# A change to a kernel

A Trainium2 kernel in raw Bass. Each change is traced through the code before it is run; then its result is given, and at the end why.

## The inputs

From the reference program:

~~~python
kernel_name = 'mk_macaron_d1_jaxref_r4_230e6f'
~~~

The reference program's inputs, by name, type and shape:

~~~text
L0_attn_X: float32 [1, 4096, 256]
L0_attn_Wq: float32 [256, 256]
L0_attn_Wk: float32 [256, 256]
L0_attn_Wv: float32 [256, 256]
L0_attn_Wo: float32 [256, 256]
L0_attn_We: float32 [32, 256]
L0_ffn_w_gate: float32 [704, 256]
L0_ffn_w_up: float32 [704, 256]
L0_ffn_w_down: float32 [256, 704]
~~~

## The kernel

This version passes the check below. Parts that the changes do not touch are left out, as marked.

~~~python
from contextlib import ExitStack, contextmanager
import numpy as np
import concourse.bass as bass
from concourse import mybir
F32 = mybir.dt.float32
F32R = mybir.dt.float32r
I32 = mybir.dt.int32
ALU = mybir.AluOpType
ACT = mybir.ActivationFunctionType
AX = mybir.AxisListType
P = 128
T = 4096
TT = T // P
D = 256
KD = D // P
H = 16
DK = D // H
DE = D // 8
I = 704
HI = I // 2
IP = 768
KI = IP // P
BLK = 16
QB = 512
NQB = T // QB
KT = T // P
QT = QB // P
KB = T // 512
STEPS = H * NQB
EPS = 1e-5
SCALE = DK ** -0.5
ABOVE = 1.0 - 2.0 ** -22
class Chain:
    def __init__(self, eng, sem):
        self.eng, self.sem, self.base, self.n = eng, sem, 0, 0
    def step(self, ins):
        self.n += 1
        ins.then_inc(self.sem, 1)
    def settle(self):
        if not is_first(self.base) or self.n:
            self.eng.wait_ge(self.sem, self.base + self.n)
    def __call__(self, ins):
        self.step(ins)
        self.settle()
    @contextmanager
    def counting(self, t, first, last, per):
        start = self.base + self.n
        self.base, self.n = start + (t - first) * per, 0
        yield
        assert self.n % per == 0, (self.n, per)
        self.base, self.n = start + (last - first) * per, 0
def is_first(t):
# ... lines 53 to 58 stand in the diff
    with eng.Fori(2, count - 2, 2) as b:
        for n in range(2):
            body(b + n, n)
    for b in range(count - 2, count):
        body(b, b % 2)
def has_next(b):
    return not isinstance(b, int) or b + 1 < NQB
def blocks_of(ap):
    return ap.rearrange("p (b i) -> p b i", i=BLK)
def spread(ap, nb):
    return ap.unsqueeze(2).to_broadcast([ap.shape[0], nb, BLK])
class Quant:
    def __init__(self, src, nb, small, xn, step):
        self.src, self.nb, self.xn, self.step = src, nb, xn, step
        self.amax, self.scale, self.inv = small[:, 0, :], small[:, 1, :], small[:, 2, :]
QUANT_STEPS = 6
def quant_front(dve, quants):
    for q, chain in quants:
        chain.settle()
        chain.step(dve.tensor_reduce(q.amax, blocks_of(q.src), AX.X, ALU.max, apply_absolute_value=True))
    for q, chain in quants:
        chain.settle()
        chain.step(dve.tensor_scalar(q.scale, q.amax, 1.0 / 6.0, 1e-12, ALU.mult, ALU.max))
    for q, chain in quants:
        chain.settle()
        chain.step(dve.reciprocal(q.inv, q.scale))
    for q, chain in quants:
        chain.settle()
        chain.step(dve.tensor_scalar(q.inv, q.inv, ABOVE, None, ALU.mult))
    for q, chain in quants:
        chain.settle()
        chain.step(dve.tensor_tensor(blocks_of(q.xn), blocks_of(q.src), spread(q.inv, q.nb), ALU.mult))
    for q, chain in quants:
        chain.settle()
        chain.step(dve.tensor_scalar(q.step.bitcast(I32), q.xn.bitcast(I32), 0x7F800000, None, ALU.bitwise_and))
    last = []
    for q, chain in quants:
        chain.settle()
        last.append(dve.tensor_scalar(q.step, q.step, 1.0, 1.5 * 2.0 ** 22, ALU.max, ALU.mult))
    return last
def quant_back(pool, chain, q, dst, free=None):
    chain(pool.tensor_tensor(q.xn, q.xn, q.step, ALU.add))
    chain(pool.tensor_tensor(q.xn, q.xn, q.step, ALU.subtract))
    if free is not None:
        pool.wait_ge(*free)
    return pool.tensor_tensor(blocks_of(dst), blocks_of(q.xn), spread(q.scale, q.nb), ALU.mult)
def three_products(pe, out, w_hi, w_lo, m_hi, m_lo, start, stop):
    pe.matmul(out, w_hi, m_hi, start=start, stop=False)
    pe.matmul(out, w_hi, m_lo, start=False, stop=False)
    return pe.matmul(out, w_lo, m_hi, start=False, stop=stop)
def weights_phase(nc, sem, weights, ident, sel, x_all, x_in, stats, out_w, dram, w_saved):
    wg, wu, wd, wq, wk, wv, wo, we = weights
    with ExitStack() as ctx:
        sb = lambda name, shape, dt=F32: ctx.enter_context(nc.sbuf_tensor(name, shape, dt))
        RP = 88
        RT = I // RP
        raw = [sb("raw_gate", [RP, RT * D]), sb("raw_up", [RP, RT * D]), sb("raw_down", [P, KD * IP])]
        xn = [sb(f"w_xn{n}", [P, RT * D]) for n in range(3)]
        step = [sb(f"w_step{n}", [P, RT * D]) for n in range(3)]
        raw_attn = [sb(f"raw_attn{n}", [P, KD, D]) for n in range(4)]
        raw_e = sb("raw_e", [DE, D])
        nbm = RT * D // BLK
        small = [sb(f"w_small{n}", [P, 3, nbm]) for n in range(3)]
        quants = []
        for m in range(3):
            rows, nb = raw[m].shape[0], raw[m].shape[1] // BLK
            quants.append(Quant(raw[m][:, :], nb, small[m][0:rows, :, 0:nb], xn[m][0:rows, 0:nb * BLK], step[m][0:rows, 0:nb * BLK]))
# ... lines 126 to 132 left out
        for m, (hi, lo, at) in enumerate([(out_w["gu_hi"], out_w["gu_lo"], 0), (out_w["gu_hi"], out_w["gu_lo"], I)]):
            for k in range(KD):
                turns = [(raw[m][:, t * D + k * P:t * D + (k + 1) * P], RP, t // 4, (t % 4) * RP) for t in range(RT)]
                cols = slice(at, at + I)
                units.append((("ffn", m), turns, lambda q: q[:, 0:2, 0:HI],
                              hi[:, k, cols].rearrange("p (a b) -> p a b", a=2), lo[:, k, cols].rearrange("p (a b) -> p a b", a=2)))
        for k in range(0, KI, 4):
            n = min(4, KI - k)
            turns = [(raw[2][:, r * IP + (k + j) * P:r * IP + (k + j + 1) * P], P, j // 2, (j % 2) * D + r * P)
                     for j in range(n) for r in range(KD)]
            units.append((("ffn", 2), turns, lambda q, n=n: q[:, 0:n // 2, :],
                          out_w["d_hi"][:, k:k + n, :].rearrange("p (a b) c -> p a (b c)", b=2),
                          out_w["d_lo"][:, k:k + n, :].rearrange("p (a b) c -> p a (b c)", b=2)))
        for m, name in enumerate(["q", "k", "v", "o"]):
            turns = [(raw_attn[m][:, r, k * P:(k + 1) * P], P, 0, k * D + r * P) for k in range(KD) for r in range(KD)]
            units.append((("attn", 3 + m), turns, lambda q: q[:, 0, :],
                          out_w[name + "_hi"].rearrange("p a b -> p (a b)"), out_w[name + "_lo"].rearrange("p a b -> p (a b)")))
        turns = [(raw_e[:, k * P:(k + 1) * P], DE, 0, k * DE) for k in range(KD)]
        units.append((("attn", 7), turns, lambda q: q[:, 0, 0:KD * DE].rearrange("p (a b) -> p a b", a=KD),
                      out_w["e_hi"][:, :, 0:DE], out_w["e_lo"][:, :, 0:DE]))
        units = units[6:] + units[0:2] + units[4:6] + units[2:4]
        with nc.Block() as block:
            @block.sync
            def _(sp):
                sp.dma_start(raw[0][:, :].rearrange("p (t d) -> p t d", d=D), wg.rearrange("(t p) d -> p t d", p=RP)).then_inc(w_loaded[0], 16)
                sp.dma_start(raw[1][:, :].rearrange("p (t d) -> p t d", d=D), wu.rearrange("(t p) d -> p t d", p=RP)).then_inc(w_loaded[1], 16)
                sp.dma_start(raw[2][:, :].rearrange("p (r i) -> p r i", r=KD)[:, :, 0:I], wd.rearrange("(r p) i -> p r i", p=P)).then_inc(w_loaded[2], 16)
# ... lines 160 to 163 left out
                for c in range(X_LOADS):
                    tiles = slice(c * TT // X_LOADS, (c + 1) * TT // X_LOADS)
# ... lines 166 to 171 left out
            def _(pool):
                pool.memset(raw[2][:, :].rearrange("p (r i) -> p r i", r=KD)[:, :, I:IP], 0.0).then_inc(pad_ready, 1)
                for name in ("e_hi", "e_lo"):
                    pool.memset(out_w[name][:, :, DE:P].bitcast(F32), 0.0).then_inc(pad_ready, 1)
                pool.memset(ident[:, :], 0.0).then_inc(ident_ready, 1)
                pool.memset(sel[:, :], 0.0).then_inc(ident_ready, 1)
                pool.wait_ge(ident_ready, 2)
                pool.affine_select(out=ident[:, :], in_=ident[:, :], compare_op=ALU.not_equal, fill=1.0,
# ... lines 180 to 184 left out
                chain = Chain(pool, w_pool)
                for m in range(2):
                    pool.wait_ge(w_front, m + 1)
                    quant_back(pool, chain, quants[m], raw[m][:, :]).then_inc(w_back, 1)
            @block.vector
            def _(dve):
                chain = Chain(dve, w_chain)
                for m in range(3):
# ... lines 193 to 195 left out
                    quant_front(dve, [(quants[m], chain)])[0].then_inc(w_front, 1)
                dve.wait_ge(w_front, 3)
                quant_back(dve, Chain(dve, w_dve_back), quants[2], raw[2][:, :]).then_inc(w_dve_back, 1)
                stats_before = {5: (0, 1), 7: (2, 3)}
                for u, (_, _, view, hi, lo) in enumerate(units):
                    for c in stats_before.get(u, ()):
                        dve.wait_ge(x_loaded[c], 16)
                        for t in range(c * TT // X_LOADS, (c + 1) * TT // X_LOADS):
                            dve.bn_stats(stats[:, t, :], x_all[:, t, :]).then_inc(x_stats, 1)
                    dve.wait_ge(w_hi_ready, u + 1)
                    dve.tensor_tensor(lo, view(ps[u % 4]), hi.bitcast(F32), ALU.subtract).then_inc(w_lo_ready, 1)
                dve.wait_ge(x_stats, TT)
            @block.tensor
            def _(pe):
                pe.wait_ge(ident_ready, 3)
                for u, ((kind, m), turns, *_) in enumerate(units):
                    if kind == "ffn" and m == 2:
                        pe.wait_ge(w_dve_back, 3)
                    elif kind == "ffn":
                        pe.wait_ge(w_back, m + 1)
                    else:
                        pe.wait_ge(w_loaded[m], 16)
                    if u >= 4:
                        pe.wait_ge(w_lo_ready, u - 3)
                    for src, rows, bank, col in turns:
                        last = pe.transpose(ps[u % 4][:, bank, col:col + rows], src, ident[0:rows, 0:rows])
                    last.then_inc(w_turned, 1)
            @block.scalar
            def _(act):
                for u, (_, _, view, hi, lo) in enumerate(units):
                    act.wait_ge(w_turned, u + 1)
                    act.activation(hi, view(ps[u % 4]), ACT.Copy).then_inc(w_hi_ready, 1)
def norm_scales(dve, link, norm, var_ready, root_ready):
    stats, mean, var, tmp, rstd, root = norm
    me, mo = stats[:, :, 1], stats[:, :, 4]
    link(dve.tensor_tensor(mean, me, mo, ALU.add))
    link(dve.tensor_scalar(mean, mean, 0.5, None, ALU.mult))
    link(dve.tensor_tensor(tmp, me, mo, ALU.subtract))
    link(dve.tensor_tensor(tmp, tmp, tmp, ALU.mult))
    link(dve.tensor_tensor(var, stats[:, :, 2], stats[:, :, 5], ALU.add))
    link(dve.tensor_scalar(var, var, 1.0 / D, EPS, ALU.mult, ALU.add))
    dve.scalar_tensor_tensor(out=var, in0=tmp, scalar=0.25, in1=var, op0=ALU.mult, op1=ALU.add).then_inc(var_ready, 1)
    dve.wait_ge(var_ready, 1)
    dve.wait_ge(root_ready, 1)
    link(dve.reciprocal(rstd, root))
    link(dve.tensor_tensor(tmp, rstd, rstd, ALU.mult))
# ... lines 242 to 275 stand in the diff
                for chain, per in chains:
# ... lines 277 to 283 stand in the diff
            def _(sp):
                if out is not None:
                    ov = out.rearrange("a (t p) d -> (a t) p d", p=P)
                    with sp.Fori(0, TT) as t:
                        sp.wait_ge(x_done, t + 1)
                        sp.dma_start(ov[t], x_all[:, t, :]).then_inc(stored, 16)
                    sp.wait_ge(stored, 16 * TT)
                else:
                    sp.wait_ge(x_done, TT)
                    sp.wait_ge(*w_saved)
# ... lines 294 to 329 stand in the diff
                    if not is_first(t):
                        dve.wait_ge(dn_ready, t)
                    dve.tensor_tensor(three(ht_lo), ht_view, three(ht_hi).bitcast(F32), ALU.subtract).then_inc(hlo_ready, 1)
                def residual(t):
                    dve.wait_ge(dn_ready, t + 1)
                    dve.scalar_tensor_tensor(out=x_all[:, t, :], in0=y_ps[:, 0:D], scalar=0.5, in1=x_all[:, t, :],
                                             op0=ALU.mult, op1=ALU.add).then_inc(x_done, 1)
# ... lines 337 to 375 stand in the diff
            def _(act):
                act.wait_ge(var_ready, 1)
                act.activation(root, var, ACT.Sqrt).then_inc(root_ready, 1)
                def x_norm(t, n):
                    if not is_first(t):
                        act.wait_ge(xh_ready, t)
# ... lines 382 to 389 stand in the diff
                        act.wait_ge(gu_ready, t)
                    act.activation(xt_hi[:, :, :].rearrange("p a b -> p (a b)"), xt_ps[:, 0:D], ACT.Copy).then_inc(xhi_ready, 1)
                def silu(t):
                    act.wait_ge(gu_ready, t + 1)
                    if not is_first(t):
                        act.wait_ge(h_ready, t)
                    act.activation(sg[:, :].rearrange("p (a b) -> p a b", a=2), g_ps[:, 0:2, 0:HI], ACT.Silu).then_inc(sg_ready, 1)
                def h_hi(t):
                    act.wait_ge(ht_ready, t + 1)
                    if not is_first(t):
# ... lines 400 to 428 stand in the diff
                    if not is_first(t):
                        pe.wait_ge(h_ready, t)
                    for j in range(4):
                        cols = slice(j * HI, (j + 1) * HI)
                        for k in range(KD):
# ... lines 434 to 445 stand in the diff
                    if not is_first(t):
                        pe.wait_ge(x_done, t)
                    for k in range(KI):
# ... lines 449 to 469 stand in the diff
    with ExitStack() as ctx:
        sb = lambda name, shape, dt=F32: ctx.enter_context(nc.sbuf_tensor(name, shape, dt))
        xh = sb("p_xh", [P, QT, D])
        xt_hi, xt_lo = [[sb(f"p_xt_{part}{n}", [P, KD, QB], F32R) for n in range(2)] for part in ("hi", "lo")]
        s_hi, s_lo = [[sb(f"p_s_{part}{n}", [P, 6, QB], F32R) for n in range(2)] for part in ("hi", "lo")]
        xt_ps = ctx.enter_context(nc.psum_tensor("p_xt_ps", [P, KD, QB], F32))
        out_ps = ctx.enter_context(nc.psum_tensor("p_out_ps", [P, 6, 512], F32))
        chain, var_ready, root_ready, rstd_ready = sem("p_chain"), sem("p_var_ready"), sem("p_root_ready"), sem("p_rstd_ready")
        xh_ready, xt_ready, xhi_ready, xlo_ready = sem("p_xh_ready"), sem("p_xt_ready"), sem("p_xhi_ready"), sem("p_xlo_ready")
        out_ready, hi_ready, lo_ready, v_copied = sem("p_out_ready"), sem("p_hi_ready"), sem("p_lo_ready"), sem("p_v_copied")
        saved = [sem(f"p_saved{n}") for n in range(2)]
        PROD = [("q", 0, 0), ("q", P, 1), ("k", 0, 2), ("k", P, 3), ("e", 0, 4)]
        V_BANKS = [5, 1]
        SPLITS = [(0, SCALE, 0), (1, SCALE, 1), (2, 1.0, 2), (3, 1.0, 3), (4, 1.0, 4), (4, 0.1, 5)]
        SPLIT_BY = [1, 2, 3, 4, 6]
        NP, NS = len(PROD) + len(V_BANKS), len(SPLITS)
        SAVES = 14
        NEXT_AFTER = 3
        with nc.Block() as block:
            @block.sync
            def _(sp):
                def body(b, n):
                    cols = slice(b * QB, (b + 1) * QB) if isinstance(b, int) else bass.ds(b * QB, QB)
                    for slot in range(NS):
                        sp.wait_ge(hi_ready, NS * b + slot + 1)
                        sp.wait_ge(lo_ready, NS * b + slot + 1)
                        hi, lo = s_hi[n][:, slot, :].bitcast(F32), s_lo[n][:, slot, :].bitcast(F32)
                        if slot < 4:
                            name, rows = "qk"[slot // 2], slice(slot % 2 * P, (slot % 2 + 1) * P)
                            sp.dma_start(scratch[name + "_hi"][rows, cols], hi).then_inc(saved[n], 16)
                            sp.dma_start(scratch[name + "_lo"][rows, cols], lo).then_inc(saved[n], 16)
                        else:
                            dst, parts = (scratch["c_key"], (hi, lo, hi)) if slot == 4 else (scratch["c_query"], (hi, hi, lo))
                            for i, part in enumerate(parts):
                                sp.dma_start(dst[i * DE:(i + 1) * DE, cols], part[0:DE, :]).then_inc(saved[n], 16)
# ... lines 505 to 508 left out
            def _(dve):
                link = Chain(dve, chain)
                norm_scales(dve, link, norm, var_ready, root_ready).then_inc(rstd_ready, 1)
                dve.wait_ge(rstd_ready, 1)
                def x_norm(b):
                    if not is_first(b):
                        dve.wait_ge(xt_ready, b)
                    for j in range(QT):
                        t = b * QT + j
                        last = dve.tensor_scalar(xh[:, j, :], x_all[:, t, :], mean[:, bass.ds(t, 1)], rstd[:, bass.ds(t, 1)],
                                                 ALU.subtract, ALU.mult)
                    last.then_inc(xh_ready, 1)
                def x_lo(b, n):
                    dve.wait_ge(xhi_ready, b + 1)
                    dve.tensor_tensor(xt_lo[n][:, :, :], xt_ps[:, :, :], xt_hi[n][:, :, :].bitcast(F32), ALU.subtract).then_inc(xlo_ready, 1)
                def body(b, n):
                    if not isinstance(b, int) or b >= 2:
                        dve.wait_ge(saved[n], 8 * SAVES * (b - n))
                    for i, (bank, scale, slot) in enumerate(SPLITS):
                        if i == NEXT_AFTER - 1 and has_next(b):
                            x_norm(b + 1)
# ... lines 530 to 532 left out
                        dve.scalar_tensor_tensor(out=s_lo[n][:, slot, :], in0=out_ps[:, bank, :], scalar=scale, in1=s_hi[n][:, slot, :].bitcast(F32),
                                                 op0=ALU.mult, op1=ALU.subtract).then_inc(lo_ready, 1)
                x_norm(0)
# ... lines 536 to 538 left out
            def _(act):
                act.wait_ge(var_ready, 1)
                act.activation(root, var, ACT.Sqrt).then_inc(root_ready, 1)
                def x_hi(b, n):
                    act.wait_ge(xt_ready, b + 1)
                    if not isinstance(b, int) or b >= 2:
                        act.wait_ge(out_ready, NP * (b - 1))
                    act.activation(xt_hi[n][:, :, :], xt_ps[:, :, :], ACT.Copy).then_inc(xhi_ready, 1)
                def body(b, n):
                    if not isinstance(b, int) or b >= 2:
                        act.wait_ge(saved[n], 8 * SAVES * (b - n))
                    for i, (bank, scale, slot) in enumerate(SPLITS):
# ... lines 551 to 555 left out
                        act.activation(s_hi[n][:, slot, :], out_ps[:, bank, :], ACT.Copy, scale=scale).then_inc(hi_ready, 1)
                    for v, bank in enumerate(V_BANKS):
                        act.wait_ge(out_ready, NP * b + len(PROD) + 1 + v)
                        for i in range(2):
                            last = act.activation(v_all[:, :, b * QT + 2 * v + i, :],
                                                  out_ps[:, bank, i * D:(i + 1) * D].rearrange("p (h i) -> p h i", h=H), ACT.Copy)
# ... lines 562 to 565 left out
            def _(pe):
                def turn(b):
                    pe.wait_ge(xh_ready, b + 1)
                    if not is_first(b):
                        pe.wait_ge(xlo_ready, b)
                    for k in range(KD):
                        for j in range(QT):
                            last = pe.transpose(xt_ps[:, k, j * P:(j + 1) * P], xh[:, j, k * P:(k + 1) * P], ident[:, :])
                    last.then_inc(xt_ready, 1)
                def body(b, n):
                    pe.wait_ge(xlo_ready, b + 1)
                    for name, col, bank in PROD:
                        if bank == NEXT_AFTER and has_next(b):
                            turn(b + 1)
                        if not is_first(b):
# ... lines 581 to 583 left out
                        cols = slice(col, col + P)
                        for k in range(KD):
                            last = three_products(pe, out_ps[:, bank, :], w[name + "_hi"][:, k, cols], w[name + "_lo"][:, k, cols],
                                                  xt_hi[n][:, k, :], xt_lo[n][:, k, :], k == 0, k == KD - 1)
                        last.then_inc(out_ready, 1)
                    for v, bank in enumerate(V_BANKS):
                        if v == 1:
                            pe.wait_ge(lo_ready, NS * b + SPLIT_BY[bank])
                        for i in range(2):
                            tok = slice((2 * v + i) * P, (2 * v + i + 1) * P)
# ... lines 594 to 611 left out
def attention_phase(nc, sem, sel, v_all, scratch):
    with ExitStack() as ctx:
        sb = lambda name, shape, dt=F32: ctx.enter_context(nc.sbuf_tensor(name, shape, dt))
# ... lines 615 to 629 left out
        filled, v_filled = sem("filled"), sem("v_filled")
# ... lines 631 to 655 left out
        with nc.Block() as block:
# ... lines 657 to 678 left out
            def _(sp):
# ... lines 680 to 683 left out
                def load_keys_b(n, head):
                    for r in range(2):
                        src = scratch["k_hi"][bass.ds(head * DK, DK), :]
                        sp.dma_start(in_blocks(key_b[n][half_rows(r, 0, DK), :]), every_other(src, r)).then_inc(kb_loaded[n], 16)
                def load_keys_a(n, head):
                    for r in range(2):
                        for i, name in enumerate(("k_hi", "k_lo")):
                            src = scratch[name][bass.ds(head * DK, DK), :]
                            sp.dma_start(in_blocks(key_a[n][half_rows(r, i * DK, DK), :]), every_other(src, r)).then_inc(k_loaded[n], 16)
# ... lines 693 to 696 left out
                def load_operand_a(n, buffers, s, loaded):
                    rows, cols = where(s)
                    for r in range(2):
                        for i in range(2):
                            sp.dma_start(buffers[n][half_rows(r, i * DK, DK), :].bitcast(F32), scratch["q_hi"][rows, cols]).then_inc(loaded[n], 16)
                        sp.dma_start(buffers[n][half_rows(r, DE, DE), :].bitcast(F32), scratch["c_query"][0:DE, cols]).then_inc(loaded[n], 16)
                def load_queries(n, s):
                    load_operand_a(n, query_a, s, q_loaded)
                    rows, cols = where(s)
                    for r in range(2):
                        sp.dma_start(query_c[n][half_rows(r, 0, HALF), :].bitcast(F32), scratch["c_query"][DE:DE + HALF, cols]).then_inc(q_loaded[n], 16)
                        sp.dma_start(query_b[n][half_rows(r, 0, DK), :].bitcast(F32), scratch["q_lo"][rows, cols]).then_inc(q_loaded[n], 16)
# ... lines 709 to 722 left out
                sp.wait_ge(filled, 2)
                load_queries(0, 0)
                load_keys_a(1, 1)
                for n in range(2):
                    sp.wait_ge(filled, 3 * n + 5)
# ... lines 728 to 771 left out
            def _(pe):
                def max_scores(t, n, keys, idx):
                    if idx == 0:
                        pe.wait_ge(mq_loaded[n], MQ_DMAS * ((t - n) // 2 + 1) if isinstance(t, int) else MQ_DMAS // 2 * (t - n) + MQ_DMAS)
# ... lines 776 to 787 left out
                def scores(s, half, kp, i):
                    cols = slice(i * P, (i + 1) * P)
# ... lines 790 to 853 left out
            def _(act):
                def take_sums(s):
                    act.wait_ge(pv_done, V_LEAD + NG * (s + 1))
                    act.wait_ge(fin_ready, F_LEAD + s)
                    act.activation(ot[:, :], o_ps[:, :], ACT.Copy).then_inc(ot_ready, 1)
                def take_result(s, n, earlier):
                    act.wait_ge(fin_ready, F_LEAD + s + 1)
                    act.wait_ge(stored[n], R_LEAD + STORES * earlier)
                    act.activation(result[n][:, :], o_fin, ACT.Copy).then_inc(result_ready, 1)
# ... lines 863 to 888 left out
            def _(dve):
                def reduce_max(t, n, idx):
# ... lines 891 to 893 left out
                    dve.tensor_reduce(tops[n][:, idx // KB, idx % KB:idx % KB + 1], bank[:, :], AX.X, ALU.max).then_inc(tops_ready, 1)
                def max_rows(t, n):
# ... lines 896 to 898 left out
                    dve.tensor_reduce(neg_max[n][:, :], tops[n][:, :, :], AX.X, ALU.max, negate=True).then_inc(neg_ready, 1)
# ... lines 900 to 914 left out
def output_phase(nc, sem, x_all, norm, w_dram, w, scratch, ffn_dram, ffn_w, ffn_reload):
    stats = norm[0]
    with ExitStack() as ctx:
        sb = lambda name, shape, dt=F32: ctx.enter_context(nc.sbuf_tensor(name, shape, dt))
        sums, inv = sb("o_sums", [P, QB]), sb("o_inv", [P, QB])
        at, scale, at_hi, at_lo = [[sb(f"o_{part}{n}", [P, KD, QB], dt) for n in range(2)]
                                   for part, dt in [("at", F32), ("scale", F32), ("at_hi", F32R), ("at_lo", F32R)]]
        y_ps = [ctx.enter_context(nc.psum_tensor(f"o_y_ps{n}", [P, QT, D], F32)) for n in range(2)]
# ... lines 923 to 927 left out
        with nc.Block() as block:
            @block.sync
            def _(sp):
# ... lines 931 to 937 left out
                def load_scales(b, n):
                    tok = slice(b * QB, (b + 1) * QB) if isinstance(b, int) else bass.ds(b * QB, QB)
                    heads = P // DK
                    for k in range(KD):
                        src = scratch["inv_sums"][k * heads:(k + 1) * heads, tok].unsqueeze(1).to_broadcast([heads, DK, QB])
                        sp.dma_start(scale[n][:, k, :], src).then_inc(loaded[n], 16)
# ... lines 944 to 951 left out
                sp.dma_start(tiled(scratch["inv_sums"]), inv[:, :]).then_inc(inv_saved, 16)
# ... lines 953 to 958 left out
            def _(act):
                def at_top(b, n):
# ... lines 961 to 963 left out
                    act.activation(at_hi[n][:, :, :], at[n][:, :, :], ACT.Copy).then_inc(ahi_ready, 1)
# ... lines 965 to 980 left out
            def _(dve):
                def divide(b, n):
                    dve.wait_ge(loaded[n], LOADS * (b // 2 + 1) if isinstance(b, int) else LOADS // 2 * (b - n) + LOADS)
                    dve.tensor_tensor(at[n][:, :, :], at[n][:, :, :], scale[n][:, :, :], ALU.mult).then_inc(at_ready, 1)
                def split(b, n):
                    dve.wait_ge(ahi_ready, b + 1)
                    dve.tensor_tensor(at_lo[n][:, :, :], at[n][:, :, :], at_hi[n][:, :, :].bitcast(F32), ALU.subtract).then_inc(alo_ready, 1)
                def body(b, n):
# ... lines 989 to 992 left out
                    dve.tensor_tensor(xb, y_ps[n][:, :, :], xb, ALU.add).then_inc(x_done, 1)
# ... lines 994 to 999 left out
                dve.reciprocal(inv[:, :], sums[:, :]).then_inc(inv_ready, 1)
# ... lines 1001 to 1003 left out
                dve.wait_ge(stats_done, TT)
def macaron_kernel(nc, x, wq, wk, wv, wo, we, w_gate, w_up, w_down, out):
    with ExitStack() as ctx:
        sem = lambda name: ctx.enter_context(nc.semaphore(name))
        def sbufs(stack, shapes):
            return {name: stack.enter_context(nc.sbuf_tensor(name, shape, dt)) for name, (shape, dt) in shapes.items()}
# ... lines 1010 to 1013 left out
        scratch = {name: nc.dram_tensor("scratch_" + name, [rows, T], F32, kind="Internal").ap()
# ... lines 1015 to 1018 left out
        x_all, ident, sel = keep["x_all"], keep["ident"], keep["sel"]
        norm = (keep["stats"], *(keep[n][:, :] for n in ("mean", "var", "tmp", "rstd", "root")))
        w_saved, ffn_reload = sem("w_saved"), sem("ffn_reload")
        with ExitStack() as values:
            v_all = values.enter_context(nc.sbuf_tensor("v_all", [P, H, TT, DK], F32))
            with ExitStack() as attn_w:
                w = sbufs(attn_w, ATTN_W)
                with ExitStack() as ffn_w:
                    wf, wo_split = sbufs(ffn_w, FFN_W), sbufs(ffn_w, OUT_W)
                    weights_phase(nc, sem, (w_gate, w_up, w_down, wq, wk, wv, wo, we), ident, sel, x_all, x, keep["stats"],
                                  {**w, **wf, **wo_split}, dram, w_saved)
                    ffn_phase(nc, sem, "_1", x_all, norm, ident, None, wf, None, (w_saved, 16 * len(dram)))
                projection_phase(nc, sem, x_all, norm, ident, w, v_all, scratch)
            attention_phase(nc, sem, sel, v_all, scratch)
        with ExitStack() as result:
# ... lines 1034 to 1037 left out
            ffn_phase(nc, sem, "_2", x_all, norm, ident, (ffn_reload, 16 * len(FFN_W)), {n: wf_2[n + "_2"] for n in FFN_W}, out, None)
INS = ["L0_attn_X", "L0_attn_Wq", "L0_attn_Wk", "L0_attn_Wv", "L0_attn_Wo", "L0_attn_We", "L0_ffn_w_gate", "L0_ffn_w_up", "L0_ffn_w_down"]
def kernel(**inputs):
# ... lines 1041 to 1044 left out
    for name in INS:
        a = np.ascontiguousarray(inputs[name])
        arrays[f"in_{name}"] = a
        args.append(nc.dram_tensor(f"in_{name}", a.shape, mybir.dt.from_np(a.dtype), kind="ExternalInput").ap())
    args.append(nc.dram_tensor("out_x", (1, T, D), F32, kind="ExternalOutput").ap())
    macaron_kernel(nc, *args)
    return run_bass_kernel_spmd(nc, [arrays], core_ids=[0]).results[0]["out_x"]
~~~

## The check

Each version is built for the chip and then run in the instruction-level simulator with its race detector on. The run must end, and the outputs must be finite and agree with the reference within bounds. A version can fail by a data race, a semaphore race, a deadlock, NaN or inf, wrong values, a read of memory that it has not written, or a refusal by the build. The simulator fills memory that was never written with NaN and refuses most reads of bytes that still belong to an earlier tile.

## Change 1, to the kernel above

~~~diff
--- before.py
+++ after.py
@@ -53,6 +53,8 @@
     return isinstance(t, int) and t == 0
 def exists(t):
     return not isinstance(t, int) or 0 <= t < TT
+def t_before(t, end):
+    return not isinstance(t, int) or t < end
 def in_pairs(eng, count, body):
     for b in range(2):
         body(b, b % 2)
@@ -242,34 +244,41 @@
     link(dve.tensor_tensor(tmp, tmp, var, ALU.mult))
     link(dve.tensor_scalar(tmp, tmp, -0.5, 1.5, ALU.mult, ALU.add))
     return dve.tensor_tensor(rstd, rstd, tmp, ALU.mult)
+MAGIC = 1.5 * 2.0 ** 22
+JOINT_STEPS = 4
+X_LEAD = 4
 def ffn_phase(nc, sem, tag, x_all, norm, ident, reload, w, out, w_saved):
     stats, mean, var, tmp, rstd, root = norm
     with ExitStack() as ctx:
         sb = lambda name, shape, dt=F32: ctx.enter_context(nc.sbuf_tensor(name + tag, shape, dt))
         pb = lambda name, shape: ctx.enter_context(nc.psum_tensor(name + tag, shape, F32))
         sm = lambda name: sem(name + tag)
-        NX, NH = D // BLK, I // BLK
-        xc, xh, xq = sb("xc", [P, D]), [sb(f"xh{n}", [P, D]) for n in range(2)], sb("xq", [P, D])
-        h = sb("h", [P, I])
-        hq, sg = sb("hq", [P, IP]), sb("sg", [P, I])
-        x_quant = [Quant(xh[n][:, :], NX, sb(f"x_small{n}", [P, 3, NX]), sb(f"x_xn{n}", [P, D])[:, :], sb(f"x_step{n}", [P, D])[:, :]) for n in range(2)]
-        h_quant = [Quant(h[:, :], NH, sb(f"h_small{n}", [P, 3, NH]), sb(f"h_xn{n}", [P, I])[:, :], sb(f"h_step{n}", [P, I])[:, :]) for n in range(2)]
+        J, JP = D + I, D + IP
+        NX, NJ = D // BLK, (D + I) // BLK
+        xc, sg = sb("xc", [P, D]), sb("sg", [P, I])
+        src, xn, step, dst = [[sb(f"{name}{n}", [P, width]) for n in range(2)] for name, width in [("src", J), ("xn", J), ("step", J), ("dst", JP)]]
+        scale = [sb(f"scale{n}", [P, NJ]) for n in range(2)]
+        around = sb("around", [P, 2])
         xt_hi, xt_lo = sb("xt_hi", [P, KD, P], F32R), sb("xt_lo", [P, KD, P], F32R)
         ht_hi, ht_lo = sb("ht_hi", [P, KI, P], F32R), sb("ht_lo", [P, KI, P], F32R)
         g_ps = pb("g_ps", [P, 4, 512])
         ht_ps = pb("ht_ps", [P, 2, 512])
         xt_ps = pb("xt_ps", [P, 512])
         y_ps = pb("y_ps", [P, 512])
+        amax, inv = [[y_ps[:, D + (2 * n + i) * NJ:D + (2 * n + i + 1) * NJ] for n in range(2)] for i in range(2)]
         ht_view = ht_ps[:, :, 0:3 * P]
         three = lambda a: a[:, :, :].rearrange("p (a b) c -> p a (b c)", a=2)
         stats_ready, var_ready, root_ready, rstd_ready = sm("stats_ready"), sm("var_ready"), sm("root_ready"), sm("rstd_ready")
-        norm_chain, x_chain, h_chain, pool_chain, pad = sm("norm_chain"), sm("x_chain"), sm("h_chain"), sm("pool_chain"), sm("pad")
+        norm_chain, joint_chain, pool_chain, filled = sm("norm_chain"), sm("joint_chain"), sm("pool_chain"), sm("filled")
         centre_ready, xc_ready, xh_ready = sm("centre_ready"), sm("xc_ready"), sm("xh_ready")
-        xn_ready, xq_ready, xt_ready, xhi_ready, xlo_ready = sm("xn_ready"), sm("xq_ready"), sm("xt_ready"), sm("xhi_ready"), sm("xlo_ready")
-        gu_ready, sg_ready, h_ready, hn_ready, hq_ready = sm("gu_ready"), sm("sg_ready"), sm("h_ready"), sm("hn_ready"), sm("hq_ready")
+        power_ready, above_ready, step_ready, q_ready = sm("power_ready"), sm("above_ready"), sm("step_ready"), sm("q_ready")
+        xt_ready, xhi_ready, xlo_ready = sm("xt_ready"), sm("xhi_ready"), sm("xlo_ready")
+        gu_ready, sg_ready, h_ready = sm("gu_ready"), sm("sg_ready"), sm("h_ready")
         ht_ready, hhi_ready, hlo_ready, dn_ready, x_done, stored = sm("ht_ready"), sm("hhi_ready"), sm("hlo_ready"), sm("dn_ready"), sm("x_done"), sm("stored")
+        def blocks_at(t):
+            return (0 if exists(t + X_LEAD) else NX), (NJ if exists(t) else NX)
         def run(eng, rounds, chains=()):
-            first, last = 4, TT - 4
+            first, last = 4, TT - 6
             for t in range(first):
                 rounds(t, t % 2)
             with eng.Fori(first, last, 2) as t, ExitStack() as counts:
@@ -277,7 +286,7 @@
                     counts.enter_context(chain.counting(t, first, last, per))
                 for n in range(2):
                     rounds(t + n, n)
-            for t in range(last, TT + 3):
+            for t in range(last, TT + 4):
                 rounds(t, t % 2)
         with nc.Block() as block:
             @block.sync
@@ -294,36 +303,42 @@
             @block.gpsimd
             def _(pool):
                 chain = Chain(pool, pool_chain)
-                pool.memset(hq[:, I:IP], 0.0).then_inc(pad, 1)
-                def x_back(t, n):
-                    pool.wait_ge(xn_ready, t + 1)
-                    quant_back(pool, chain, x_quant[n], xq[:, :], None if is_first(t) else (xt_ready, t)).then_inc(xq_ready, 1)
-                def h_back(t, n):
-                    pool.wait_ge(hn_ready, t + 1)
-                    quant_back(pool, chain, h_quant[n], hq[:, 0:I], None if is_first(t) else (ht_ready, t)).then_inc(hq_ready, 1)
+                pool.memset(around[:, 0:1], -MAGIC).then_inc(filled, 1)
+                pool.memset(around[:, 1:2], MAGIC).then_inc(filled, 1)
+                for n in range(2):
+                    pool.memset(dst[n][:, J:JP], 0.0).then_inc(filled, 1)
+                def joint_back(t, n):
+                    lo, hi = blocks_at(t)
+                    cols = slice(lo * BLK, hi * BLK)
+                    pool.wait_ge(step_ready, t + X_LEAD + 1)
+                    chain(pool.tensor_tensor(xn[n][:, cols], xn[n][:, cols], step[n][:, cols], ALU.add))
+                    chain(pool.tensor_tensor(xn[n][:, cols], xn[n][:, cols], step[n][:, cols], ALU.subtract))
+                    if exists(t + X_LEAD - 2):
+                        pool.wait_ge(xt_ready, t + X_LEAD - 1)
+                    if exists(t - 2):
+                        pool.wait_ge(ht_ready, t - 1)
+                    pool.tensor_tensor(blocks_of(dst[n][:, cols]), blocks_of(xn[n][:, cols]), spread(scale[n][:, lo:hi], hi - lo), ALU.mult).then_inc(q_ready, 1)
                 def rounds(t, n):
-                    if exists(t + 3):
-                        x_back(t + 3, 1 - n)
                     if exists(t):
-                        h_back(t, n)
-                for t in range(3):
-                    x_back(t, t % 2)
-                run(pool, rounds, [(chain, 4)])
+                        joint_back(t, n)
+                for t in range(-X_LEAD, 0):
+                    joint_back(t, t % 2)
+                run(pool, rounds, [(chain, 2)])
             @block.vector
             def _(dve):
                 norm_scales(dve, Chain(dve, norm_chain), norm, var_ready, root_ready).then_inc(rstd_ready, 1)
                 dve.wait_ge(rstd_ready, 1)
                 dve.tensor_scalar(tmp, mean, -1.0, None, ALU.mult).then_inc(centre_ready, 1)
-                x_steps, h_steps = Chain(dve, x_chain), Chain(dve, h_chain)
+                chain = Chain(dve, joint_chain)
                 def x_lo(t):
                     dve.wait_ge(xhi_ready, t + 1)
                     if not is_first(t):
                         dve.wait_ge(gu_ready, t)
                     dve.tensor_tensor(xt_lo[:, :, :].rearrange("p a b -> p (a b)"), xt_ps[:, 0:D],
                                       xt_hi[:, :, :].rearrange("p a b -> p (a b)").bitcast(F32), ALU.subtract).then_inc(xlo_ready, 1)
-                def hidden(t):
+                def hidden(t, n):
                     dve.wait_ge(sg_ready, t + 1)
-                    dve.tensor_tensor(h[:, :].rearrange("p (a b) -> p a b", a=2), sg[:, :].rearrange("p (a b) -> p a b", a=2),
+                    dve.tensor_tensor(src[n][:, D:J].rearrange("p (a b) -> p a b", a=2), sg[:, :].rearrange("p (a b) -> p a b", a=2),
                                       g_ps[:, 2:4, 0:HI], ALU.mult).then_inc(h_ready, 1)
                 def h_lo(t):
                     dve.wait_ge(hhi_ready, t + 1)
@@ -337,39 +352,38 @@
                 def statistics(t):
                     dve.wait_ge(x_done, t + 1)
                     dve.bn_stats(stats[:, t, :], x_all[:, t, :]).then_inc(stats_ready, 1)
+                def joint_front(t, n):
+                    lo, hi = blocks_at(t)
+                    cols, small = slice(lo * BLK, hi * BLK), slice(lo, hi)
+                    if exists(t + X_LEAD):
+                        dve.wait_ge(xh_ready, t + X_LEAD + 1)
+                    if exists(t):
+                        dve.wait_ge(h_ready, t + 1)
+                    chain(dve.tensor_reduce(amax[n][:, small], blocks_of(src[n][:, cols]), AX.X, ALU.max, apply_absolute_value=True))
+                    if exists(t + X_LEAD - 2):
+                        dve.wait_ge(q_ready, t + X_LEAD - 1)
+                    chain(dve.tensor_scalar(scale[n][:, small], amax[n][:, small], 1.0 / 6.0, 1e-12, ALU.mult, ALU.max))
+                    chain(dve.reciprocal(inv[n][:, small], scale[n][:, small]))
+                    chain(dve.scalar_tensor_tensor(out=blocks_of(xn[n][:, cols]), in0=spread(inv[n][:, small], hi - lo), scalar=ABOVE,
+                                                   in1=blocks_of(src[n][:, cols]), op0=ALU.mult, op1=ALU.mult))
+                    dve.tensor_scalar(step[n][:, cols].bitcast(I32), xn[n][:, cols].bitcast(I32), 0x7F800000, None, ALU.bitwise_and).then_inc(power_ready, 1)
                 def rounds(t, n):
                     if exists(t):
-                        hidden(t)
+                        hidden(t, n)
                     if exists(t + 1):
                         x_lo(t + 1)
+                    if exists(t - 4):
+                        residual(t - 4)
                     if exists(t - 3):
-                        residual(t - 3)
-                    if exists(t - 2):
-                        h_lo(t - 2)
-                    if exists(t - 3) and out is None:
-                        statistics(t - 3)
-                    quants = []
-                    if exists(t + 3):
-                        dve.wait_ge(xq_ready, t + 2)
-                        dve.wait_ge(xh_ready, t + 4)
-                        quants.append((x_quant[1 - n], x_steps))
+                        h_lo(t - 3)
+                    if exists(t - 4) and out is None:
+                        statistics(t - 4)
                     if exists(t):
-                        if exists(t - 2):
-                            dve.wait_ge(hq_ready, t - 1)
-                        dve.wait_ge(h_ready, t + 1)
-                        quants.append((h_quant[n], h_steps))
-                    last = quant_front(dve, quants)
-                    if exists(t):
-                        last.pop().then_inc(hn_ready, 1)
-                    if exists(t + 3):
-                        last.pop().then_inc(xn_ready, 1)
-                for t in range(3):
-                    dve.wait_ge(xh_ready, t + 1)
-                    if t >= 2:
-                        dve.wait_ge(xq_ready, t - 1)
-                    quant_front(dve, [(x_quant[t % 2], x_steps)])[0].then_inc(xn_ready, 1)
+                        joint_front(t, n)
+                for t in range(-X_LEAD, 0):
+                    joint_front(t, t % 2)
                 x_lo(0)
-                run(dve, rounds, [(x_steps, QUANT_STEPS), (h_steps, QUANT_STEPS)])
+                run(dve, rounds, [(chain, JOINT_STEPS)])
                 if out is None:
                     dve.wait_ge(stats_ready, TT)
             @block.scalar
@@ -382,8 +396,15 @@
                     act.activation(xc[:, :], x_all[:, t, :], ACT.Identity, bias=tmp[:, bass.ds(t, 1)]).then_inc(xc_ready, 1)
                     act.wait_ge(xc_ready, t + 1)
                     if not isinstance(t, int) or t >= 2:
-                        act.wait_ge(xn_ready, t - 1)
-                    act.activation(xh[n][:, :], xc[:, :], ACT.Copy, scale=rstd[:, bass.ds(t, 1)]).then_inc(xh_ready, 1)
+                        act.wait_ge(power_ready, t - 1)
+                    act.activation(src[n][:, 0:D], xc[:, :], ACT.Copy, scale=rstd[:, bass.ds(t, 1)]).then_inc(xh_ready, 1)
+                def rounder(t, n):
+                    lo, hi = blocks_at(t)
+                    part = step[n][:, lo * BLK:hi * BLK]
+                    act.wait_ge(power_ready, t + X_LEAD + 1)
+                    act.activation(part, part, ACT.Relu, scale=MAGIC, bias=around[:, 0:1]).then_inc(above_ready, 1)
+                    act.wait_ge(above_ready, t + X_LEAD + 1)
+                    act.activation(part, part, ACT.Identity, bias=around[:, 1:2]).then_inc(step_ready, 1)
                 def x_hi(t):
                     act.wait_ge(xt_ready, t + 1)
                     if not is_first(t):
@@ -400,29 +421,34 @@
                         act.wait_ge(dn_ready, t)
                     act.activation(three(ht_hi), ht_view, ACT.Copy).then_inc(hhi_ready, 1)
                 def rounds(t, n):
-                    if exists(t + 3):
-                        x_norm(t + 3, 1 - n)
-                    if exists(t - 2):
-                        h_hi(t - 2)
+                    if t_before(t, TT + 1):
+                        rounder(t - 1, 1 - n)
+                    if exists(t + X_LEAD):
+                        x_norm(t + X_LEAD, n)
+                    if exists(t - 3):
+                        h_hi(t - 3)
                     if exists(t + 1):
                         silu(t + 1)
                     if exists(t + 2):
                         x_hi(t + 2)
                 act.wait_ge(centre_ready, 1)
-                for t in range(3):
+                act.wait_ge(filled, 2)
+                x_norm(0, 0)
+                for t in range(1, X_LEAD):
                     x_norm(t, t % 2)
+                    rounder(t - 1 - X_LEAD, (t - 1) % 2)
                 x_hi(0)
                 silu(0)
                 x_hi(1)
                 run(act, rounds)
             @block.tensor
             def _(pe):
-                def turn_x(t):
-                    pe.wait_ge(xq_ready, t + 1)
+                def turn_x(t, n):
+                    pe.wait_ge(q_ready, t + 1)
                     if not is_first(t):
                         pe.wait_ge(xlo_ready, t)
                     for k in range(KD):
-                        last = pe.transpose(xt_ps[:, k * P:(k + 1) * P], xq[:, k * P:(k + 1) * P], ident[:, :])
+                        last = pe.transpose(xt_ps[:, k * P:(k + 1) * P], dst[n][:, k * P:(k + 1) * P], ident[:, :])
                     last.then_inc(xt_ready, 1)
                 def gate_up(t):
                     pe.wait_ge(xlo_ready, t + 1)
@@ -434,12 +460,12 @@
                             last = three_products(pe, g_ps[:, j, 0:HI], xt_hi[:, k, :], xt_lo[:, k, :], w["gu_hi"][:, k, cols],
                                                   w["gu_lo"][:, k, cols], k == 0, k == KD - 1)
                     last.then_inc(gu_ready, 1)
-                def turn_h(t):
-                    pe.wait_ge(hq_ready, t + 1)
+                def turn_h(t, n):
+                    pe.wait_ge(q_ready, t + X_LEAD + 1)
                     if not is_first(t):
                         pe.wait_ge(hlo_ready, t)
                     for k in range(KI):
-                        last = pe.transpose(ht_ps[:, k // 3, (k % 3) * P:(k % 3 + 1) * P], hq[:, k * P:(k + 1) * P], ident[:, :])
+                        last = pe.transpose(ht_ps[:, k // 3, (k % 3) * P:(k % 3 + 1) * P], dst[n][:, D + k * P:D + (k + 1) * P], ident[:, :])
                     last.then_inc(ht_ready, 1)
                 def down(t):
                     pe.wait_ge(hlo_ready, t + 1)
@@ -449,21 +475,21 @@
                         last = three_products(pe, y_ps[:, 0:D], ht_hi[:, k, :], ht_lo[:, k, :], w["d_hi"][:, k, :], w["d_lo"][:, k, :],
                                               k == 0, k == KI - 1)
                     last.then_inc(dn_ready, 1)
-                pe.wait_ge(pad, 1)
+                pe.wait_ge(filled, 4)
                 if reload is not None:
                     pe.wait_ge(*reload)
-                turn_x(0)
+                turn_x(0, 0)
                 gate_up(0)
-                turn_x(1)
+                turn_x(1, 1)
                 def rounds(t, n):
                     if exists(t + 1):
                         gate_up(t + 1)
                     if exists(t + 2):
-                        turn_x(t + 2)
+                        turn_x(t + 2, n)
+                    if exists(t - 3):
+                        down(t - 3)
                     if exists(t - 2):
-                        down(t - 2)
-                    if exists(t - 1):
-                        turn_h(t - 1)
+                        turn_h(t - 2, n)
                 run(pe, rounds)
 def projection_phase(nc, sem, x_all, norm, ident, w, v_all, scratch):
     stats, mean, var, tmp, rstd, root = norm
~~~

### Trace

**Step 1, the hunks.**
- `t_before` is added beside `exists`.
- `ffn_phase` buffers: `xh/xq/h/hq` and the `Quant` objects become joint pairs `src`, `xn`, `step` (960 wide), `dst` (1024) and `scale` (60), plus `around`. `amax` and `inv` become slices of PSUM `y_ps`.
- Semaphores: `joint_chain`, `filled`, `power_ready`, `above_ready`, `step_ready`, `q_ready` replace the x/h ones.
- `run`: the loop covers 4..26, the tail 26..35.
- GpSimd: `joint_back` replaces `x_back/h_back`.
- Vector: `joint_front` replaces the two quant fronts. `residual` moves to t-4 and `h_lo` to t-3.
- Scalar: `rounder` is added, `x_norm` leads by 4, and `h_hi` moves to t-3.
- Tensor: turns read `dst[n]`. `down` is at t-3 and `turn_h` at t-2, after `down`.

**Step 2, shapes.** `J` = 960, `JP` = 1024, `NX` = 16, `NJ` = 60. The `amax`/`inv` slices start at 256, 316, 376 and 436 and end at 496, inside the 512 fp32 of `y_ps`. `y_ps` is one bank, and the phase's PSUM is 4+2+1+1 = 8 banks. The slices miss columns 0:256, which hold the down product, so no bytes are shared. The bank is shared, which step 6 takes up.

**Step 3, operand rules and values.** The `scalar_tensor_tensor` reads `inv` from PSUM and `src` from SBUF: one PSUM tensor input, within the Vector limit. PSUM writes are fp32. GpSimd touches only `xn`, `step`, `scale` and `dst`, all SBUF. `rounder` computes Relu(M·p − M) + M, which equals M·max(p,1) for powers of two p; with |xn| below 6, p is at most 4 and the values fit. That matches the old `ALU.max, ALU.mult`. The bias columns are filled before `act.wait_ge(filled, 2)` passes, and PE waits for `filled` 4, which covers both `dst` pads.

**Step 4, start-up: can it deadlock?** `joint_front(-4)` and `(-3)` need `xh_ready` 1 and 2. `joint_front(-2)` needs `q_ready` 1 from `joint_back(-4)`, which needs `step_ready` 1. `rounder(-4)` is issued after `x_norm(1)`, so it is reachable. `joint_front(-1)` needs `q_ready` 2, hence `rounder(-3)`, issued after `x_norm(2)`. `joint_back(-2)` waits `xt_ready` 1 from `turn_x(0)`, which needs only `q_ready` 1. `rounder(-1)` is in round 0, behind `x_hi(1)`, which needs `turn_x(1)` and so `q_ready` 2. No cycle appears.

In a middle round t=10, PE's `down(7)` needs `hlo_ready` 8, that is `h_hi(7)` after `turn_h(7)` of PE round 9. `turn_h(8)` needs `q_ready` 13, that is `joint_back(8)`, fed by `rounder(8)` in ACT round 9. `turn_h(7)`, `joint_back(8)` and `rounder(8)` are all in earlier rounds; `h_hi(7)` is in ACT round 10 and `h_lo(7)` in Vector round 10. The tail ends with `residual(31)` in round 35, so `x_done` reaches 32.

**Step 5, counts.** `joint_front` makes four chained steps, equal to `JOINT_STEPS`; `joint_back` makes two, equal to the `(chain, 2)` given. In the loop the largest t is 25, and t+4 = 29 exists. The smallest is 4, and t-4 = 0 exists. The symbolic `blocks_at` gives (0, 60) correctly.

**Step 6, who uses the `y_ps` bank at once?** In Vector round t, `h_lo(t-3)` increments `hlo_ready` to t-2 and `joint_front(t)` follows. Its first instruction writes `amax[n]` in `y_ps`; the scale step reads it, the reciprocal writes `inv`, and the multiply reads `inv`. PE `down(t-3)` starts on `pe.wait_ge(hlo_ready, t-2)` and `x_done` t-3, and writes `y_ps[:, 0:D]` with 18 matmuls.

Does any wait hold `joint_front(t)` until `dn_ready` t-2? Its waits are `xh_ready` t+5, `h_ready` t+1 and `q_ready` t+3. At t=10 that is `xh_ready` 15, `h_ready` 11 and `q_ready` 13. `x_norm(14)` needs `power_ready` 13, `joint_front(8)`. `joint_back(8)` needs `xt_ready` 13 and `ht_ready` 9. None requires `down(7)`.

In the other direction, does `down(7)` wait for `joint_front(10)`? PE's earlier `turn_x(12)` waits `q_ready` 13, again `joint_back(8)`. Nothing orders the two. The same `h_lo(7)` releases both streams, so overlap is the natural timing, from round 3 (`down(0)` against `joint_front(3)`) onward. The Trainium skill's page "PSUM — Partial Sum Buffer" says a TensorE write and a VectorE access to one bank and quadrant at once raise an error even at disjoint columns. Both use all 128 partitions.

**Step 7, the moved reuse guards.** Old code guarded the h part with `if exists(t - 2): dve.wait_ge(hq_ready, t - 1)`. The new guard is `if exists(t + X_LEAD - 2): dve.wait_ge(q_ready, t + X_LEAD - 1)`. At t=28 and 29, t+2 is 30 and 31, so the wait happens. At t=30, t+2 = 32 fails and the wait is skipped, although `joint_front(30)` writes `scale[0]`, `xn[0]` and `step[0]` in columns still used by `joint_back(28)`.

Is there an indirect order? `joint_back(28)` raises `q_ready` to 33. In Vector round 30, `hidden(30)` goes back to `gate_up(30)`, behind `turn_x(30)` with `q_ready` 31. `x_lo(31)` goes back to `turn_x(31)`, `q_ready` 32. `residual(26)` and `h_lo(27)` go back to PE round 29, where `turn_h(27)` needs `q_ready` 32. The `xh_ready` wait is absent, since 34 does not exist. Nothing reaches 33. The same holds at t=31 against `joint_back(29)`. This is a second unordered pair, in SBUF.

**Step 8, remaining reuse.** `src[n][:, D:J]` is rewritten by `hidden(t)` after the settled chain of `joint_front(t-2)`, except for the bitwise step, which does not read `src`. `x_norm` waits `power_ready` before reusing `src[n][:, 0:D]`. The x part of `dst[n]` is guarded by `xt_ready` t+3, the h part by `ht_ready` t-1; both name the tile two earlier. SBUF grows by about 6 KiB per partition, and the total cannot be formed from the printed lines.

**Step 9, weighing.** The bank overlap of step 6 comes first, from round 3 on and in nearly every round. The unguarded `scale`/`xn`/`step` reuse of step 7 comes in the last two joint rounds. Both are accesses nothing orders. No deadlock or illegal operand was found. The forecast is a race, most likely reported on the `y_ps` bank, else at t=30.

Verdict before the run: it fails with a data race (chance of passing: 5 in 100).

### Result

The version failed with a data race.

~~~text
PsumBankConflict: PSUM bank conflict (core 0): PE WRITE(y_ps_1) and the earlier DVE WRITE(y_ps_1) both use PSUM bank 7, partitions 0-31, and nothing orders them: the earlier instruction is DVE instruction #126 and engine PE is only synchronized with DVE instructions through #125.
Prior Instruction I-636 : DVE TensorReduce wait:S[h_ready_1]>=4 out=[dt.float32@y_ps_1_set+376:[[512, 128], [1, 60]]] in=[dt.float32@src1_1_set:[[960, 128], [16, 60], [1, 16]]] op=AluOpType.max axis=AxisListType.X apply_absolute_value=True  update:S[joint_chain_1]++1
Current Instruction I-1368 :  PE Matmult wait:S[hlo_ready_1]>=1 out=[dt.float32@y_ps_1_set:[[512, 128], [1, 256]]] in=[dt.float32r@d_hi_set:[[1536, 128], [1, 256]], dt.float32r@ht_hi_1_set:[[768, 128], [1, 128]]] start_tensor_calc=True stop_tensor_calc=False tile_size=(128, 128) tile_position=(0, 0) 
~~~

## Trying a fix

Step 6 names it: `y_ps_1_set+376` is `amax[1]` of `joint_front(-3)`, `joint_front(-1)` or an odd round; `h_ready_1`>=4 makes it `joint_front(3)`, and `hlo_ready_1`>=1 makes the matmul `down(0)`. Scratch needs SBUF, all eight banks being taken. Step 7's guard is mended too.

~~~diff
--- before.py
+++ after.py
@@ -266,5 +266,5 @@
         xt_ps = pb("xt_ps", [P, 512])
         y_ps = pb("y_ps", [P, 512])
-        amax, inv = [[y_ps[:, D + (2 * n + i) * NJ:D + (2 * n + i + 1) * NJ] for n in range(2)] for i in range(2)]
+        amax, inv = [[sb(f"{name}{n}", [P, NJ]) for n in range(2)] for name in ("amax", "inv")]
         ht_view = ht_ps[:, :, 0:3 * P]
         three = lambda a: a[:, :, :].rearrange("p (a b) c -> p a (b c)", a=2)
@@ -361,5 +361,5 @@
                         dve.wait_ge(h_ready, t + 1)
                     chain(dve.tensor_reduce(amax[n][:, small], blocks_of(src[n][:, cols]), AX.X, ALU.max, apply_absolute_value=True))
-                    if exists(t + X_LEAD - 2):
+                    if not isinstance(t, int) or t + X_LEAD >= 2:
                         dve.wait_ge(q_ready, t + X_LEAD - 1)
                     chain(dve.tensor_scalar(scale[n][:, small], amax[n][:, small], 1.0 / 6.0, 1e-12, ALU.mult, ALU.max))
~~~

The down product alone then uses the `y_ps` bank, ordered by `dn_ready` and `x_done`. The new buffers add 960 bytes per partition, and likely fit, since `weights_phase` holds larger buffers beside the same weights. The waits added at t=30 and 31 ask for 33 and 34, which `joint_back(28)` and `joint_back(29)` supply without needing either front. A fault hidden behind the first remains the main risk. Chance of passing: 84 in 100.

The patched version passed the check.

The run confirms that both edits together pass, not that the guard edit mattered, since no run tested it alone; the patched version was not run on a chip. The patch cures the conflict and gives up only the PSUM placement of `amax` and `inv`. "Scratch needs SBUF" is false: `g_ps` fills 4·352 = 1408 columns, which three banks hold, so packing it, with its matmuls cut at the bank edges, would free a bank.

## Why change 1 failed

The deciding rule is in the Trainium skill's page "PSUM — Partial Sum Buffer" and in the message: accesses by two engines to one bank and quadrant must be ordered, whatever the bytes. By that page overlapping accesses on a chip raise `PSUM_COLLISION`, and a colliding Vector write is mostly dropped. Before the change the small values lay in SBUF, and `dn_ready` and `x_done` ordered `down` and `residual` on `y_ps`.

The trace in hindsight. The forecast was right, and step 6 decided it.

False in step 6: "`joint_back(8)` needs `xt_ready` 13 and `ht_ready` 9". The code gives t + X_LEAD - 1 = 11 and t - 1 = 7; these lead to `turn_x(10)` and `turn_h(6)` in PE round 8, so the conclusion holds. False in step 4: `turn_x(0)` "needs only `q_ready` 1"; `pe.wait_ge(filled, 4)` and, with a reload, `pe.wait_ge(*reload)` come before it. False in step 3: GpSimd touches "only `xn`, `step`, `scale` and `dst`"; it also fills `around`, which is in SBUF too, so the conclusion holds. Loose in step 1: the loop `Fori(4, 26, 2)` covers rounds 4 to 25, and round 26 is the first of the tail.

Step 7's missing `q_ready` 33 and 34 at t = 30 and 31 recounts correctly, but the failing run stopped earlier and no run had that fault alone.

To carry over. When scratch values move into spare columns of a PSUM bank, check that every access to it, reads included, is ordered against every other engine's accesses to that bank in the same quadrants, disjoint columns included. When a guard is shifted by a lead, check that its `exists` test still holds in every round in which the guarded reuse happens, the last ones included.
